# A change to a kernel

A Trainium2 kernel in raw Bass. Each change is traced through the code before it is run; then its result is given, and at the end why.

## The inputs

The reference program's inputs, by name, type and shape:

~~~text
x: float32 [4, 256, 256]
fside_BxSxS_0: float32 [4, 256, 256]
cond_512: float32 [4, 64]
L0_cond_w: float32 [256]
L0_cond_u: float32 [256]
L0_ffn_gate_w: float32 [8, 256]
L0_ffn_w1: float32 [8, 512, 256]
L0_ffn_w2: float32 [8, 256, 512]
L0_ffn_w3: float32 [8, 512, 256]
L1_cond_w: float32 [256]
L1_cond_u: float32 [256]
L1_ffn_Wg: float32 [256, 8]
L1_ffn_W1: float32 [8, 256, 352]
L1_ffn_W3: float32 [8, 256, 352]
L1_ffn_W2: float32 [8, 352, 256]
L1_ffn_sw1: float32 [256, 352]
L1_ffn_sw3: float32 [256, 352]
L1_ffn_sw2: float32 [352, 256]
L2_cond_w: float32 [256]
L2_cond_u: float32 [256]
L2_ffn_w_gate: float32 [704, 256]
L2_ffn_w_up: float32 [704, 256]
L2_ffn_w_down: float32 [256, 704]
L2_ffn_up_reorder_index: int32 [256]
L2_ffn_down_reorder_index: int32 [704]
L3_cond_w: float32 [256]
L3_cond_u: float32 [256]
L3_ffn_gate_w: float32 [1024, 256]
L3_ffn_up_w: float32 [1024, 256]
L3_ffn_down_w: float32 [256, 1024]
~~~

## The kernel

This version passes the check below. Parts that the changes do not touch are left out, as marked.

~~~python
import concourse.bass as bass
from concourse import mybir
from contextlib import ExitStack
FP32 = mybir.dt.float32
BF16 = mybir.dt.bfloat16
I32 = mybir.dt.int32
U32 = mybir.dt.uint32
ALU = mybir.AluOpType
ACT = mybir.ActivationFunctionType
AX = mybir.AxisListType
P = 128
BATCH, TIME, CH = 4, 256, 256
TOK = BATCH * TIME
TILES = TOK // P
KT = CH // P
LAYERS = 4
E = 8
GROUPS = KT * BATCH
F0, F1, F2, F3 = 512, 352, 704, 1024
J0, J1, J2, J3 = 4, 3, 6, 8
CAP = TOK // E
T0 = (2 * TOK + E * (P - 1)) // P + 1
T1 = TILES + E
# ... lines 24 to 33 left out
def program(nc, x_in, side_in, cond_in, wu_in, gw0_in, w1_0_in, w3_0_in, w2_0_in, gw1_in, w1_1_in, w3_1_in,
            w2_1_in, gu2_in, down2_in, idx2_in, w3q_in, out):
    ctx = ExitStack()
    with ctx:
        def sb(name, shape, dt=FP32):
            return ctx.enter_context(nc.sbuf_tensor(name, shape, dt))
        def sem(name):
            return ctx.enter_context(nc.semaphore(name))
# ... lines 42 to 45 left out
        big = sb("big", [P, 24576])
        r3 = sb("r3", [P, 6144])
        x_tok = sb("x_tok", [P, TILES, CH])
        ratio = sb("ratio", [P, LAYERS * GROUPS, TIME])
        v_cb = sb("v_cb", [P, GROUPS, TIME])
        ek = sb("ek", [P, GROUPS, TIME])
# ... lines 52 to 57 stand in the diff
        NE1 = E + 1
        a1 = KT * NE1 * F1
        w1_1 = big[:, 0:a1].rearrange("p (k e f) -> p k e f", k=KT, e=NE1)
        w3_1 = big[:, a1:2 * a1].rearrange("p (k e f) -> p k e f", k=KT, e=NE1)
        w2_1 = big[:, 2 * a1:2 * a1 + J1 * NE1 * CH].rearrange("p (k e f) -> p k e f", k=J1, e=NE1)
# ... lines 63 to 72 left out
        c_tok = v_cb[:, :, :].rearrange("p g t -> p (g t)").rearrange("p (t c) -> p t c", t=TILES)
# ... lines 74 to 79 left out
        xg = sb("xg", [P, CH])
# ... lines 81 to 84 left out
        y_b = sb("y_b", [P, CH])
        back_a, back_b = (x[:, :, :].rearrange("p g t -> p (g t)").rearrange("p (t c) -> p t c", t=TILES)
                          for x in (v_cb, ek))
        back1 = w1_1[:, 0, 1:E + 1, :].rearrange("p e f -> p (e f)")[:, 0:TILES * CH]\
            .rearrange("p (t c) -> p t c", t=TILES)
        silu_w, h_w, h_q, q_a, q_b, hT_flat = (big[:, a1 + i * F3:a1 + (i + 1) * F3] for i in range(6))
        hT_w = hT_flat.rearrange("p (j t) -> p j t", j=J3)
        x_a, x_b = (big[:, a1 + 6 * F3 + i * CH:a1 + 6 * F3 + (i + 1) * CH] for i in range(2))
        acc = sb("acc", [P, 2, TIME])
        later = sb("later", [P, 2, TIME + 1])
        ones_row = spare[:, 3 * TIME:4 * TIME]
        rbuf = sb("rbuf", [P, TIME])
        cond = acc[:, 0, :].rearrange("p (b d) -> p b d", b=BATCH)
        wu = sb("wu", [P, 2, LAYERS, KT])
        tf = sb("tf", [P, 4, BATCH])
# ... lines 100 to 110 left out
        row_no = sb("row_no", [P, GU2])
        idx2 = sb("idx2", [P, GU2], I32)
        idx2f = sb("idx2f", [P, GU2])
# ... lines 114 to 127 left out
        qs = sb("qs", [P, 3, 32])
# ... lines 129 to 131 left out
        psH = ctx.enter_context(nc.psum_tensor("psH", [P, 1024], FP32))
        psX = ctx.enter_context(nc.psum_tensor("psX", [P, KT, P], FP32))
        psY = ctx.enter_context(nc.psum_tensor("psY", [P, CH], FP32))
        psR = psA[:, 512:768]
# ... lines 136 to 147 stand in the diff
        dve_step = sem("dve_step")
        tf_sum, tf_exp, w_exp, dec_exp, ek_min, ek_exp, euk_min, euk_exp, sig_done = (sem(n) for n in (
            "tf_summed", "tf_exp", "w_exp", "decay_exp", "k_clamped", "ek_done", "euk_clamped",
            "euk_done", "sigmoid_done"))
        grp_made, grp_turned, grp_kept = sem("wkv_group_made"), sem("wkv_group_transposed"), sem("wkv_group_kept")
        c_made = sem("c_made")
        c_tile_made = sem("c_tile_made")
        cT_turned, cT_kept = sem("cT_transposed"), sem("cT_kept")
        scored, logits_out, exps_in, exps_out, hot_set, ranked, routed = (sem(n) for n in (
            "scored", "scores_read", "exp_args_made", "exps_made", "one_hot_made", "ranked", "routed"))
        scattered0, scattered1 = sem("scattered0"), sem("scattered1")
        gathered, gather_used = [sem(f"gathered_{t}") for t in range(TILES)], sem("gathered_rows_used")
        scan_ready, own_ready, scanned, own_added, fwd_scanned = (sem(n) for n in (
            "wkv_scan_inputs_made", "wkv_own_terms_made", "wkv_scanned", "wkv_own_terms_added", "wkv_forward_scanned"))
        sums_joined = sem("wkv_forward_and_backward_sums_joined")
        bwd_scanned = [scanned, sem("wkv_backward_scanned_k")]
        wq_made, wq_turned, wq_kept = sem("weights_quantised"), sem("weights_transposed"), sem("weights_kept")
        idx2_set = sem("idx2_set")
        out_put = sem("out_stored")
        class Stage:
            def __init__(self, name, up_read=None):
                self.x_in = sem(f"{name}_x_in")
                self.x_copied = sem(f"{name}_x_copied")
                self.xT_ps = sem(f"{name}_xT_ps")
                self.xT_sb = sem(f"{name}_xT_sb")
                self.gate_ps = sem(f"{name}_gate_ps")
                self.up_ps = sem(f"{name}_up_ps")
                self.silu_sb = sem(f"{name}_silu_sb")
                self.h_sb = sem(f"{name}_h_sb")
                self.hT_ps = sem(f"{name}_hT_ps")
                self.hT_sb = sem(f"{name}_hT_sb")
                self.y_ps = sem(f"{name}_y_ps")
                self.y_sb = sem(f"{name}_y_sb")
# ... lines 181 to 186 stand in the diff
            def link(self, instruction):
                self.n += 1
                instruction.then_inc(self.semaphore, 1)
                self.engine.wait_ge(self.semaphore, self.base + self.n)
# ... lines 191 to 205 left out
        def row(tile, i):
            return tile[:, bass.ds(i, 1), :].rearrange("p a t -> p (a t)")
        def ratio_of(layer):
            return ratio[:, layer * GROUPS:(layer + 1) * GROUPS, :].rearrange("p g t -> p (g t)")\
                .rearrange("p (k t c) -> p t k c", k=KT, t=TILES)
        block = ctx.enter_context(nc.Block())
        @block.sync
# ... lines 213 to 219 stand in the diff
            sp.dma_start(idx2[:, :], idx2_in).then_inc(ld_idx2, 16)
            sp.wait_ge(zeros_set, 1)
            for i in range(T0 // TILES):
                sp.dma_start(slots0[i * TOK:(i + 1) * TOK, :].rearrange("(p r) c -> p (r c)", p=P), zeros)\
                  .then_inc(zeros_put, 16)
            sp.dma_start(slots1[0:TOK, :].rearrange("(p r) c -> p (r c)", p=P), zeros).then_inc(zeros_put, 16)
            for src, dst in ((w1_0_in, w1_0), (w3_0_in, w3_0), (w2_0_in, w2_0)):
                sp.dma_start(dst, src).then_inc(ld_w0, 16)
            def load_slots(S, slots, t, turned):
                if turned is not None:
                    sp.wait_ge(S.xT_ps, turned)
                sp.dma_start(xg[:, :], slots[bass.ds(t * P, P), :]).then_inc(S.x_in, 16)
            def store_results(S, ys, t, made):
                sp.wait_ge(S.y_sb, made)
                sp.dma_start(ys[bass.ds(t * P, P), :], y_b[:, :]).then_inc(S.y_out, 16)
            sp.wait_ge(scattered0, 16 * 2 * TILES)
            load_slots(S0, slots0, 0, None)
            load_slots(S0, slots0, 1, 1)
            with sp.Fori(0, T0 - 2) as t:
                load_slots(S0, slots0, t + 2, t + 2)
                store_results(S0, ys0, t, t + 1)
            for t in (T0 - 2, T0 - 1):
# ... lines 242 to 250 stand in the diff
            load_slots(S1, slots1, 0, AHEAD)
            load_slots(S1, slots1, 1, AHEAD + 1)
            with sp.Fori(0, E - 2) as t:
                load_slots(S1, slots1, t + 2, t + AHEAD + 2)
                store_results(S1, ys1, t, t + AHEAD + 1)
            for t in (E - 2, E - 1):
                store_results(S1, ys1, t, t + AHEAD + 1)
            sp.wait_ge(wq_made, U2 + U3 + 2)
            sp.dma_start(rawd2, down2_in[:, 1, :]).then_inc(ld_rawd2[1], 16)
            with sp.Fori(0, TILES) as t:
                sp.wait_ge(S23.y_sb, t + TILES + 1)
                sp.dma_start(out[bass.ds(t * P, P), :], x_tok[:, bass.ds(t, 1), :].rearrange("p a c -> p (a c)"))\
                  .then_inc(out_put, 16)
            sp.wait_ge(out_put, 16 * TILES)
        @block.gpsimd
        def _(pool):
# ... lines 267 to 282 left out
            def gather2(r, dst, semaphore):
                pool.indirect_dma_start(
                    out=dst, out_offset=None, in_=gu2_in,
                    in_offset=bass.IndirectOffsetOnAxis(ap=idx2[:, r:r + 1].bitcast(U32), axis=0)).then_inc(semaphore, 16)
            def wkv_inputs(n, j, g, first=False, meanwhile=()):
                if not first:
                    pool.wait_ge(bwd_scanned[1], n)
                pool.tensor_tensor(scan_in[:, 1, :], row(ek, g), ones_row, ALU.mult).then_inc(scan_ready, 1)
                if not first:
                    pool.wait_ge(bwd_scanned[0], n)
                pool.tensor_tensor(scan_in[:, 0, :], row(ek, g), row(v_cb, g), ALU.mult).then_inc(scan_ready, 1)
                if not first:
                    pool.wait_ge(own_added, n)
                pool.tensor_tensor(own, row(ratio, j), row(v_cb, g), ALU.mult).then_inc(own_ready, 1)
# ... lines 297 to 299 left out
                pool.wait_ge(sums_joined, n + 1)
                pool.tensor_tensor(acc[:, 0, :], acc[:, 0, :], own, ALU.add).then_inc(own_added, 1)
            pool.wait_ge(ek_exp, 1)
# ... lines 303 to 308 stand in the diff
            pool.wait_ge(zeros_put, 16 * (T0 // TILES + 1))
            pool.wait_ge(routed, 1)
            for t in range(TILES):
                for slot in (slot_a, slot_b):
# ... lines 313 to 324 stand in the diff
            pool.wait_ge(S0.y_out, 16 * T0)
            pool.wait_ge(grp_made, LAYERS * GROUPS)
            pool.wait_ge(own_ready, LAYERS * GROUPS)
# ... lines 328 to 340 left out
            for t in range(TILES):
                pool.indirect_dma_start(
                    out=slots1, out_offset=bass.IndirectOffsetOnAxis(ap=slot_w1[:, t:t + 1].bitcast(U32), axis=0),
                    in_=c_tok[:, t, :], in_offset=None).then_inc(scattered1, 16)
# ... lines 345 to 350 left out
            pool.wait_ge(S1.y_out, 16 * E)
# ... lines 352 to 356 left out
            pool.wait_ge(S1.x_copied, TILES)
            for layer in (2, 3):
                with pool.Fori(0, TILES) as t:
                    pool.wait_ge(sig_done, 1 + TILES * (layer - 1) + t + 1)
                    if layer == 3:
                        pool.wait_ge(S23.x_copied, t + 1)
# ... lines 363 to 367 left out
        def _(pe):
            def turn(dst, src, rows=P):
                return pe.transpose(dst, src, ident[0:rows, 0:rows])
            def turn_group(j):
                pe.wait_ge(grp_made, j + 1)
                pe.wait_ge(grp_kept, j)
                for h in range(2):
                    mm = turn(psR[:, h * P:(h + 1) * P], rbuf[:, h * P:(h + 1) * P])
                mm.then_inc(grp_turned, 1)
            cT = [hT_b[:, KT * i:KT * (i + 1), :] for i in range(2)]
            psC = [psA[:, 0:CH].rearrange("p (k t) -> p k t", k=KT), psB[:, 0:CH].rearrange("p (k t) -> p k t", k=KT)]
            def turn_c(layer, c, t):
                n = layer * TILES + t
                pe.wait_ge(c_made, n + 1)
                if t >= 2:
                    pe.wait_ge(cT_kept, n - 1)
                for k in range(KT):
                    mm = turn(psC[t % 2][:, k, :], c[:, t, k * P:(k + 1) * P])
                mm.then_inc(cT_turned, 1)
            def score(layer, t):
                pe.wait_ge(cT_kept, layer * TILES + t + 1)
                for k in range(KT):
                    mm = pe.matmul(psS[:, t, :], cT[t % 2][:, k, :], gw[layer][:, k, :],
                                   start=(k == 0), stop=(k == KT - 1))
                mm.then_inc(scored, 1)
            def rank(layer):
                pe.wait_ge(hot_set, layer + 1)
                mm = pe.matmul(psK[:, :, :], tri[:, :], one_hot[:, :, :], start=True, stop=False)
                for i in range(TILES):
                    n = TILES - i
                    mm = pe.matmul(psK[:, i + 1:TILES + 1, :], ones[:, :],
                                   one_hot[:, i:i + 1, :].to_broadcast([P, n, E]), start=False, stop=(i == TILES - 1))
                mm.then_inc(ranked, 1)
            def x_turn(S, t, ready, first=False):
                ready(t)
                if not first:
                    pe.wait_ge(S.xT_sb, t)
                for k in range(KT):
                    mm = turn(psX[:, k, :], xg[:, k * P:(k + 1) * P])
                mm.then_inc(S.xT_ps, 1)
            def in_product(S, ps, F, weights, done):
                for c in range(0, F, 512):
                    n = min(512, F - c)
                    for k in range(KT):
                        mm = pe.matmul(ps[:, c:c + n], xgT[:, k, :], weights(k, c, n), start=(k == 0), stop=(k == KT - 1))
                mm.then_inc(done, 1)
            def gate_up(S, t, F, wg, wu_, first=False):
# ... lines 415 to 418 left out
                if not first:
                    pe.wait_ge(S.up_read, t)
                in_product(S, psB, F, wu_, S.up_ps)
            def h_turn(S, t, h, F, first=False):
                pe.wait_ge(S.h_sb, t + 1)
                if not first:
                    pe.wait_ge(S.hT_sb, t)
                for j in range((F + P - 1) // P):
                    n = min(P, F - j * P)
                    mm = turn(psH[0:n, j * P:(j + 1) * P], h[:, j * P:j * P + n])
                mm.then_inc(S.hT_ps, 1)
            def down(S, t, hT, F, wd, first=False):
                pe.wait_ge(S.hT_sb, t + 1)
                if not first:
                    pe.wait_ge(S.y_sb, t)
                J = (F + P - 1) // P
                for j in range(J):
                    n = min(P, F - j * P)
                    mm = pe.matmul(psY[:, :], hT[0:n, j, :], wd(j, n), start=(j == 0), stop=(j == J - 1))
                mm.then_inc(S.y_ps, 1)
            pe.wait_ge(consts, 9)
            pe.wait_ge(grp_made, 1)
            for h in range(2):
                mm = turn(psR[:, h * P:(h + 1) * P], rbuf[:, h * P:(h + 1) * P])
            mm.then_inc(grp_turned, 1)
            turn_group(1)
            pe.wait_ge(ld_gate, 32)
# ... lines 446 to 465 left out
            pe.wait_ge(ld_w0, 48)
# ... lines 467 to 478 left out
            def turn_unit2(u, first=False):
# ... lines 480 to 482 left out
                for k in range(KT):
                    for r in range(2):
                        mm = turn(psW[:, 2 * k + r, :], wq[:, r * CH + k * P:r * CH + (k + 1) * P])
                mm.then_inc(wq_turned, 1)
# ... lines 487 to 492 left out
            step0(T0 - 2, lambda: turn_unit2(0, first=True))
            step0(T0 - 1, lambda: turn_unit2(1), last=True)
            h_turn(S0, T0 - 1, h_b, F0)
# ... lines 496 to 507 stand in the diff
                for k in range(4):
                    mm = turn(psW[:, k, :], wq[:, k * P:(k + 1) * P])
                mm.then_inc(wq_turned, 1)
# ... lines 511 to 515 left out
            def turn_last2(i):
                pe.wait_ge(wq_made, U2 + U3 + i + 1)
                pe.wait_ge(wq_kept, U2 + U3 + i)
                for k in range(KT if i == 0 else J2):
                    cols = min(P, F2 - k * P)
                    dst = psW[0:cols, k, :] if k < 4 else psR[0:cols, (k - 4) * P:(k - 3) * P]
                    mm = turn(dst, wq[:, k * P:k * P + cols])
                mm.then_inc(wq_turned, 1)
            def shared(t):
                pe.wait_ge(S1.x_copied, t + 1)
            def expert(t):
# ... lines 527 to 535 stand in the diff
                gate_up(S1, t, F1, *w1e(e_in))
                if not last:
                    x_turn(S1, t + 1, ready)
                down(S1, t - 1, hT_b, F1, wd1(e_down), first=first)
                if unit is not None:
                    turn_unit3(unit)
                if rest is not None:
                    turn_last2(rest)
            step1(1, 0, 0, shared, 0, first=True)
# ... lines 545 to 551 stand in the diff
            assert U3 == AHEAD + E
            step1(AHEAD + E, 0, E, shared_late, U3 - 1)
            for t in range(U3 + 1, T1 - 1):
# ... lines 555 to 561 left out
            L3 = (F3, lambda k, c, n: gate3[:, k, c:c + n], lambda k, c, n: up3[:, k, c:c + n],
                  lambda j, n: down3[0:n, j, :])
            def tile_ready(t):
                pe.wait_ge(S23.x_copied, t + 1)
# ... lines 566 to 570 left out
            def up(t, layer, first=False):
                if not first:
                    pe.wait_ge(S23.up_read, t)
# ... lines 574 to 588 left out
                step(t, (L2, L2, L2))
            step(TILES - 1, (L2, L2, L3))
            step(TILES, (L2, L3, L3))
# ... lines 592 to 600 stand in the diff
                act.wait_ge(grp_turned, n + 1)
                act.activation(ratio[:, bass.ds(j, 1), :].rearrange("p a t -> p (a t)"), psR, ACT.Copy)\
                   .then_inc(grp_kept, 1)
            def keep_cT(layer, t):
# ... lines 605 to 611 left out
            def keep_xT(S, t, first=False):
                act.wait_ge(S.xT_ps, t + 1)
                if not first:
                    act.wait_ge(S.up_ps, t)
                act.activation(xgT[:, :, :], psX[:, :, :], ACT.Copy).then_inc(S.xT_sb, 1)
            def silu(S, t, dst, F, first=False):
                act.wait_ge(S.gate_ps, t + 1)
                if not first:
                    act.wait_ge(S.up_read, t)
                act.activation(dst[:, 0:F], psA[:, 0:F], ACT.Silu).then_inc(S.silu_sb, 1)
            def keep_hT(S, t, hT, F, first=False):
                act.wait_ge(S.hT_ps, t + 1)
                if not first:
                    act.wait_ge(S.y_ps, t)
                full, rest = F // P, F % P
                done = act.activation(hT[:, 0:full, :].rearrange("p j t -> p (j t)"), psH[:, 0:full * P], ACT.Copy)
                if rest:
                    done = act.activation(hT[0:rest, full, :], psH[0:rest, full * P:(full + 1) * P], ACT.Copy)
                done.then_inc(S.hT_sb, 1)
            act.wait_ge(tf_sum, 1)
            act.activation(tf[:, 1, :], tf[:, 0, :], ACT.Exp, scale=-1.0).then_inc(tf_exp, 1)
            act.activation(wu[:, 0, :, :], wu[:, 0, :, :], ACT.Exp).then_inc(w_exp, 1)
# ... lines 634 to 645 stand in the diff
                if b < BATCH:
                    for k in range(KT):
                        keep_group(KT * b + k, k * BATCH + b)
# ... lines 649 to 658 stand in the diff
            def keep_y(S, t, stored):
                act.wait_ge(S.y_ps, t + 1)
                if stored is not None:
                    act.wait_ge(S.y_out, 16 * stored)
                act.activation(y_b[:, :], psY[:, :], ACT.Copy).then_inc(S.y_sb, 1)
# ... lines 664 to 681 left out
            keep_hT(S0, T0 - 1, hT_b, F0)
            keep_y(S0, T0 - 1, T0 - 1)
            for u in range(2, U2):
                keep_unit2(u)
# ... lines 686 to 697 stand in the diff
                act.wait_ge(wq_turned, U2 + i + 1)
                act.activation(r3[:, 0:4096].rearrange("p (m f) -> p m f", f=F3)[:, :, bass.ds(i * P, P)], psW[:, :, :],
                               ACT.Copy).then_inc(wq_kept, 1)
            def keep_down3(r, c):
                act.wait_ge(wq_turned, U2 + TILES + 2 * r + c + 1)
                act.activation(down3[:, 4 * c:4 * c + 4, r * P:(r + 1) * P], psW[:, :, :], ACT.Copy).then_inc(wq_kept, 1)
            def keep_last2(i):
                act.wait_ge(wq_turned, U2 + U3 + i + 1)
                if i == 0:
                    done = act.activation(gu2[:, :, (GU2 - 1) * P:GU2 * P], psW[:, 0:KT, :], ACT.Copy)
                else:
                    r, rest = i - 1, F2 % P
                    act.activation(down2[:, 0:4, r * P:(r + 1) * P], psW[:, :, :], ACT.Copy)
# ... lines 711 to 721 stand in the diff
            def step1(t, unit=None, copy=None, keep=None, first=False, last=False):
                keep_hT(S1, t - 1, hT_b, F1, first=first)
                silu(S1, t, silu_b, F1)
# ... lines 725 to 753 left out
            def sigmoid3(t):
                act.wait_ge(c_tile_made, t + 1)
                act.wait_ge(S23.y_sb, t + 1)
                act.activation(row(sig, t), row(x_tok, t), ACT.Sigmoid).then_inc(sig_done, 1)
# ... lines 758 to 764 left out
            with act.Fori(2, TILES - 1) as t:
                step(t, F2, F2, t - 2)
            step(TILES - 1, F2, F3, TILES - 3)
            step(TILES, F2, F3, TILES - 2)
# ... lines 769 to 776 stand in the diff
            link = steps.link
            tt, ts, stt = dve.tensor_tensor, dve.tensor_scalar, dve.scalar_tensor_tensor
            def wkv_group(n, j, g, first=False, reads=None):
# ... lines 780 to 786 left out
                for made, i in enumerate((1, 0)):
# ... lines 788 to 790 left out
                    dve.tensor_tensor_scan(later[:, i, TIME - 1::-1], d_all, backwards[i], 0.0,
                                           ALU.mult, ALU.add).then_inc(bwd_scanned[i], 1)
# ... lines 793 to 797 left out
                stt(acc[:, 0, :], later[:, 0, 1:TIME + 1], d, acc[:, 0, :], ALU.mult, ALU.add).then_inc(sums_joined, 1)
                steps.all()
                link(tt(acc[:, 1, :], acc[:, 1, :], row(ratio, j), ALU.add))
                if alone:
                    dve.wait_ge(own_ready, n + 1)
                    dve.wait_ge(sums_joined, n + 1)
                    tt(acc[:, 0, :], acc[:, 0, :], own, ALU.add).then_inc(own_added, 1)
# ... lines 805 to 811 left out
            def early_group(j, g):
                dve.wait_ge(bwd_scanned[0], j)
                tt(scan_in[:, 0, :], ek[:, g, :], v_cb[:, g, :], ALU.mult).then_inc(scan_ready, 2)
                dve.wait_ge(own_added, j)
                tt(own, ratio[:, j, :], v_cb[:, g, :], ALU.mult).then_inc(own_ready, 1)
                wkv_group(j, j, g, reads=[scan_in[:, 0, :], ek[:, g, :]])
            def make_c(layer, c, sg, t):
                tt(row(c, t).rearrange("p (k c) -> p k c", k=KT), row(sg, t).rearrange("p (k c) -> p k c", k=KT),
                   ratio_of(layer)[:, bass.ds(t, 1), :, :].rearrange("p a k c -> p (a k) c"), ALU.mult)\
                    .then_inc(c_made, 1)
# ... lines 822 to 834 left out
            def route0():
# ... lines 836 to 843 left out
                tt(one_hot[:, 0:TILES, :], hot1, hot2, ALU.add).then_inc(hot_set, 1)
# ... lines 845 to 854 left out
                for hot, v, slot in ((hot1, V[4], slot_a), (hot2, V[5], slot_b)):
                    link(tt(ab, hot, tmp, ALU.mult))
                    reduce_e(v, ab, ALU.add)
                    link(dve.tensor_copy(slot[:, :], v))
                link(tt(cmpt[:, :, :], cnt[0:1, 2, :].rearrange("p (o e) -> p o e", o=1).to_broadcast([1, T0, E]),
                        tile_no[:, :].rearrange("p (t o) -> p t o", o=1).to_broadcast([1, T0, E]), ALU.is_le))
# ... lines 861 to 866 stand in the diff
                    link(tt(tmp, ab, over_e(top), ALU.max))
                    link(ts(tmp, tmp, 0.02, None, ALU.mult))
                    link(tt(keep, diff, tmp, ALU.is_le))
                link(ts(R[9], R[9], 0.0, None, ALU.max))
                link(ts(tmp, hot1, -1.0, 1.0, ALU.mult, ALU.add))
                tt(keep2, keep2, tmp, ALU.mult).then_inc(exps_in, 1)
# ... lines 873 to 878 left out
            def route1():
# ... lines 880 to 885 left out
                tt(R[8], over_e(V[6]), s, ALU.subtract).then_inc(exps_in, 1)
# ... lines 887 to 904 left out
            class Quant:
                def __init__(self, src, dst, a, b, q, size, least):
                    self.src, self.dst, self.a, self.b, self.q = src, dst, a, b, q
                    self.size, self.least, self.blocks = size, least, src.shape[-1] // size
                def scaled(self, dst, src, i):
                    if self.blocks == 1:
                        return ts(dst, src, self.q[:, i, 0:1], None, ALU.mult)
                    per_block = self.q[:, i, 0:self.blocks].rearrange("p (b o) -> p b o", o=1)
                    return tt(dst.rearrange("p (b c) -> p b c", c=self.size), src.rearrange("p (b c) -> p b c", c=self.size),
                              per_block.to_broadcast([P, self.blocks, self.size]), ALU.mult)
                def largest(self):
                    return dve.tensor_reduce(out=self.q[:, 0, 0:self.blocks],
                                             in_=self.src.rearrange("p (b c) -> p b c", c=self.size),
                                             axis=AX.X, op=ALU.max, apply_absolute_value=True)
                def scale(self):
                    q = self.q[:, :, 0:self.blocks]
                    if self.least is None:
                        return ts(q[:, 1, :], q[:, 0, :], 1.0 / FP8_MAX, None, ALU.mult)
                    return ts(q[:, 1, :], q[:, 0, :], 1.0 / FP8_MAX, self.least, ALU.mult, ALU.max)
                def inverse(self):
                    return dve.reciprocal(self.q[:, 2, 0:self.blocks], self.q[:, 1, 0:self.blocks])
                def divided(self):
                    return self.scaled(self.b, self.src, 2)
                def exponent(self):
                    return ts(self.a.bitcast(U32), self.b.bitcast(U32), EXPONENT, None, ALU.bitwise_and)
                def magic(self):
                    return ts(self.a, self.a, MIN_NORMAL, ROUND, ALU.max, ALU.mult)
                def add(self):
                    return tt(self.b, self.b, self.a, ALU.add)
                def subtract(self):
                    return tt(self.b, self.b, self.a, ALU.subtract)
                def result(self):
                    return self.scaled(self.dst, self.b, 1)
            def quantise(z):
                link(z.largest())
                link(z.scale())
                link(z.inverse())
                link(z.divided())
                link(z.exponent())
                link(z.magic())
                link(z.add())
                link(z.subtract())
            QUANT_STEPS = 8
            def make_h(S, t, src, dst, F, first=False):
                dve.wait_ge(S.silu_sb, t + 1)
                dve.wait_ge(S.up_ps, t + 1)
                if not first:
                    dve.wait_ge(S.hT_ps, t)
# ... lines 953 to 966 stand in the diff
            link(ts(tf[:, 2, :], tf[:, 1, :], 0.5, 0.5, ALU.mult, ALU.add))
            link(ts(tf[:, 3, :], tf[:, 1, :], 0.2, 0.8, ALU.mult, ALU.add))
            link(dve.tensor_copy(tfo[:, :].rearrange("p (k b) -> p k b", k=KT),
                                 tf[:, 3:4, :].to_broadcast([P, KT, BATCH])))
            dve.wait_ge(dec_exp, 1)
# ... lines 972 to 985 stand in the diff
            with dve.Fori(1, BATCH) as b:
                steps.enter(b - 1, KT * WKV_STEPS)
                for k in range(KT):
                    wkv_group(KT * b + k, k * BATCH + b, k * BATCH + b)
                dve.wait_ge(grp_kept, KT * b)
                for i in range(TILES // BATCH):
                    make_c(0, c0, sig0, TILES // BATCH * (b - 1) + i)
            steps.leave(BATCH - 1)
            dve.wait_ge(grp_kept, GROUPS)
# ... lines 995 to 1003 stand in the diff
                h0(g - EARLY, first=(g == EARLY))
                wkv_group(GROUPS + g, GROUPS + g, g)
            for layer in (2, 3):
# ... lines 1007 to 1012 left out
            def quant2(u, first=False):
# ... lines 1014 to 1017 left out
                z.result().then_inc(wq_made, 1)
# ... lines 1019 to 1034 left out
            def quant3(u, i, pair):
# ... lines 1036 to 1039 left out
                z.result().then_inc(wq_made, 1)
            def add_y(S, t, tile):
                dve.wait_ge(S.y_ps, t + 1)
                tt(row(x_tok, tile), row(x_tok, tile), psY[:, :], ALU.add).then_inc(S.y_sb, 1)
            def h1(t, first=False):
                make_h(S1, t, silu_b, h_b, F1, first=first).then_inc(S1.h_sb, 1)
# ... lines 1046 to 1056 left out
            for i in range(T1 - U3):
                t = U3 + i
                h1(t)
                if i < 3:
# ... lines 1061 to 1066 left out
                    z = Quant(src, wq[:, 0:w], wt_a[:, 0:w], wt_b[:, 0:w], qs, w, None)
                    quantise(z)
                    dve.wait_ge(wq_turned, U2 + U3 + i)
# ... lines 1070 to 1077 stand in the diff
                    .then_inc(gather_used, 1)
            def x_quant(tile, size, least):
                return Quant(row(c_tok, tile), xg[:, :], x_a, x_b, xs, size, least)
            def h_quant(F, size, least):
                return Quant(h_w[:, 0:F], h_q[:, 0:F], q_a[:, 0:F], q_b[:, 0:F], qs, size, least)
            def make_h23(t, F):
                dve.wait_ge(S23.silu_sb, t + 1)
                dve.wait_ge(S23.up_ps, t + 1)
                tt(h_w[:, 0:F], silu_w[:, 0:F], psB[:, 0:F], ALU.mult).then_inc(S23.up_read, 1)
            X2, X3 = (CH, None), (32, 1e-30)
            H2, H3 = (F2, F2, None), (F3, 32, 1e-30)
            def only_x(t, first=False):
# ... lines 1090 to 1094 left out
                z.result().then_inc(S23.x_copied, 1)
            def h_and_x(t, H, X, tile, tile_y, first=False):
# ... lines 1097 to 1100 left out
                dve.wait_ge(S23.up_read, t + 1)
# ... lines 1102 to 1111 left out
                x.result().then_inc(S23.x_copied, 1)
                if not first:
                    dve.wait_ge(S23.hT_ps, t)
                h.result().then_inc(S23.h_sb, 1)
            def only_h(t, tile_y):
                z = h_quant(*H3)
                make_h23(t, H3[0])
                dve.wait_ge(S23.up_read, t + 1)
                quantise(z)
# ... lines 1121 to 1129 stand in the diff
            h_and_x(0, H2, X2, 2, 0, first=True)
            with dve.Fori(1, TILES - 2) as t:
                steps.enter(t - 1, 2 * QUANT_STEPS)
# ... lines 1133 to 1135 left out
                h_and_x(t, H2, X3, t + 2 - TILES, t - 1)
            h_and_x(TILES, H3, X3, 2, TILES - 1)
            with dve.Fori(TILES + 1, 2 * TILES - 2) as t:
# ... lines 1139 to 1146 stand in the diff
    import concourse.bacc as bacc
    from concourse.bass_utils import run_bass_kernel_spmd
    a = {k: np.asarray(v) for k, v in inputs.items()}
# ... lines 1150 to 1158 left out
    wu = np.stack([np.stack([a[f"L{i}_cond_{n}"].reshape(KT, P) for i in range(LAYERS)]) for n in "wu"])
# ... lines 1160 to 1187 left out
~~~

## The check

Each version is built for the chip and then run in the instruction-level simulator with its race detector on. The run must end, and the outputs must be finite and agree with the reference within bounds. A version can fail by a data race, a semaphore race, a deadlock, NaN or inf, wrong values, a read of memory that it has not written, or a refusal by the build. The simulator fills memory that was never written with NaN and refuses most reads of bytes that still belong to an earlier tile. The race detector takes semaphore waits and drains, with what follows from them, as order. Queue order serves between TensorE's matmuls and transposes, except in the row-tile case below; on another engine it does not order a compute instruction's write after an earlier compute instruction's read, whatever the distance. It also counts as data races, when nothing orders them, two engines on one PSUM bank and 32-partition quadrant, reads included; two matmuls from different row tiles of one tiling mode into one bank and quadrant; and two Pool instructions in which different Q7 cores both read or both write the same 16 partitions, the cores being counted from each operand's start partition. A wait on an engine's compute instruction covers its earlier compute instructions. Most reads of SBUF or PSUM bytes last written under another tensor's name are refused, padding included.

## Change 1, to the kernel above

~~~diff
--- before.py
+++ after.py
@@ -52,6 +52,9 @@
         spare = sb("spare", [P, 2432])
         scan_in = spare[:, 0:2 * TIME].rearrange("p (i t) -> p i t", i=2)
         own = spare[:, 2 * TIME:3 * TIME]
+        BATCH_PARTS = (slice(0, 1), slice(1, BATCH))
+        def by_batch(x):
+            return x.rearrange("p (k b) t -> p k b t", k=KT)
         w1_0 = big[:, 0:8192].rearrange("p (k e f) -> p k e f", k=KT, e=E)
         w3_0 = big[:, 8192:16384].rearrange("p (k e f) -> p k e f", k=KT, e=E)
         w2_0 = big[:, 16384:24576].rearrange("p (k e f) -> p k e f", k=J0, e=E)
@@ -136,12 +139,13 @@
         psW = psH[:, 512:1024].rearrange("p (k c) -> p k c", k=4)
         psS = psB[:, 512:576].rearrange("p (t e) -> p t e", t=TILES)
         psK = psB[:, 768:840].rearrange("p (t e) -> p t e", t=TILES + 1)
-        ld_x, ld_side, ld_small, ld_gate, ld_w0, ld_shared1, ld_w1, ld_idx2 = (sem(n) for n in (
-            "x_loaded", "side_loaded", "small_loaded", "router_loaded", "w0_loaded", "shared1_loaded", "w1_loaded",
+        ld_x, ld_small, ld_gate, ld_w0, ld_shared1, ld_w1, ld_idx2 = (sem(n) for n in (
+            "x_loaded", "small_loaded", "router_loaded", "w0_loaded", "shared1_loaded", "w1_loaded",
             "idx2_loaded"))
         consts, zeros_set, zeros_put, ld_raw2 = (sem(n) for n in (
             "consts_set", "zeros_set", "slots_zeroed", "raw2_gathered"))
         ld_rawd2 = [sem("raw_down2_first_loaded"), sem("raw_down2_second_loaded")]
+        ld_side = [sem("side_first_batch_loaded"), sem("side_loaded")]
         ld_last2 = sem("last_raw2_gathered")
         ld_raw3 = [sem("raw3_loaded_even"), sem("raw3_loaded_odd")]
         pool_step = sem("pool_step")
@@ -181,6 +185,7 @@
                 self.y_out = sem(f"{name}_y_out")
                 self.up_read = sem(f"{name}_up_read") if up_read else self.h_sb
         S0, S1, S23 = Stage("l0"), Stage("l1"), Stage("l23", True)
+        EUK0 = KT * len(BATCH_PARTS)
         class Steps:
             def __init__(self, engine, semaphore):
                 self.engine, self.semaphore, self.base, self.n = engine, semaphore, 0, 0
@@ -213,7 +218,9 @@
         def _(sp):
             sp.dma_start(wu[:, :, :, :], wu_in).then_inc(ld_small, 16)
             sp.dma_start(cond, cond_in).then_inc(ld_small, 16)
-            sp.dma_start(v_cb[:, :, :], side_in).then_inc(ld_side, 16)
+            for i, part in enumerate(BATCH_PARTS):
+                sp.dma_start(by_batch(v_cb[:, :, :])[:, :, part, :], by_batch(side_in)[:, :, part, :])\
+                  .then_inc(ld_side[i], 16)
             sp.dma_start(x_tok[:, :, :], x_in.rearrange("(t p) c -> p t c", p=P)).then_inc(ld_x, 16)
             sp.dma_start(gw[0][:, :, :], gw0_in).then_inc(ld_gate, 16)
             sp.dma_start(gw[1][:, :, :], gw1_in).then_inc(ld_gate, 16)
@@ -242,9 +249,8 @@
                 store_results(S0, ys0, t, t + 1)
             for src, dst in ((w1_1_in, w1_1), (w3_1_in, w3_1), (w2_1_in, w2_1)):
                 sp.dma_start(dst[:, :, 0:1, :], src[:, :, 0:1, :]).then_inc(ld_shared1, 16)
-            for t in range(TILES):
+            for t, e0, e1 in ((0, 1, 2), (2, 2, 3), (4, 3, 4), (TILES - 1, 4, 6), (TILES - 1, 6, 9)):
                 sp.wait_ge(gathered[t], 32)
-            for e0, e1 in ((1, 3), (3, 6), (6, 9)):
                 for src, dst in ((w1_1_in, w1_1), (w3_1_in, w3_1), (w2_1_in, w2_1)):
                     sp.dma_start(dst[:, :, e0:e1, :], src[:, :, e0:e1, :]).then_inc(ld_w1, 16)
             sp.wait_ge(scattered1, 16 * TILES)
@@ -303,6 +309,8 @@
             pool.wait_ge(euk_exp, KT)
             wkv_inputs(0, 0, 0, first=True)
             wkv_inputs(1, BATCH, BATCH)
+            pool.wait_ge(ek_exp, 2)
+            pool.wait_ge(euk_exp, EUK0)
             with pool.Fori(1, BATCH) as b:
                 for k in range(KT):
                     wkv_inputs(KT * b + k, k * BATCH + b, k * BATCH + b)
@@ -313,12 +321,13 @@
                     pool.indirect_dma_start(
                         out=slots0, out_offset=bass.IndirectOffsetOnAxis(ap=slot[:, t:t + 1].bitcast(U32), axis=0),
                         in_=c0[:, t, :], in_offset=None).then_inc(scattered0, 16)
-            pool.wait_ge(euk_exp, LAYERS * KT)
+            pool.wait_ge(euk_exp, EUK0 + KT)
             pool.wait_ge(scattered0, 16 * 2 * TILES)
             pool.wait_ge(idx2_set, 1)
             assert GROUPS - EARLY == U2
             for g in range(EARLY, GROUPS):
                 wkv_inputs(GROUPS + g, GROUPS + g, g, meanwhile=(2 * (g - EARLY), 2 * (g - EARLY) + 1))
+            pool.wait_ge(euk_exp, EUK0 + (LAYERS - 1) * KT)
             for layer in (2, 3):
                 with pool.Fori(0, GROUPS) as g:
                     wkv_inputs(layer * GROUPS + g, layer * GROUPS + g, g)
@@ -496,12 +505,6 @@
             down(S0, T0 - 1, hT_b, F0, wd0(T0 - 1))
             for u in range(2, U2):
                 turn_unit2(u)
-            for t in range(TILES):
-                turn_c(1, c_tok, t)
-                if t > 0:
-                    score(1, t - 1)
-            score(1, TILES - 1)
-            rank(1)
             def turn_unit3(u):
                 pe.wait_ge(wq_made, U2 + u + 1)
                 pe.wait_ge(wq_kept, U2 + u)
@@ -527,9 +530,16 @@
                 pe.wait_ge(S1.x_in, (t - AHEAD) * 16 + 16)
             def shared_late(t):
                 pe.wait_ge(S1.x_copied, t - E + 1)
+            for t in range(TILES):
+                turn_c(1, c_tok, t)
+                if t > 0:
+                    score(1, t - 1)
+                if t == TILES // 2 - 1:
+                    x_turn(S1, 0, shared, first=True)
+            score(1, TILES - 1)
             pe.wait_ge(ld_shared1, 16 * 3)
-            x_turn(S1, 0, shared, first=True)
             gate_up(S1, 0, F1, *w1e(0), first=True)
+            rank(1)
             x_turn(S1, 1, shared)
             def step1(t, e_in, e_down, ready, unit=None, rest=None, first=False, last=False):
                 h_turn(S1, t - 1, h_b, F1, first=first)
@@ -545,7 +555,7 @@
             with pe.Fori(2, AHEAD - 1) as t:
                 step1(t, 0, 0, shared, t - 1)
             step1(AHEAD - 1, 0, 0, expert, AHEAD - 2)
-            pe.wait_ge(ld_w1, 16 * 3 * 3)
+            pe.wait_ge(ld_w1, 16 * 3 * 5)
             with pe.Fori(AHEAD, AHEAD + E - 1) as t:
                 step1(t, t - AHEAD + 1, t - AHEAD, expert, t - 1)
             step1(AHEAD + E - 1, E, E - 1, shared_late, AHEAD + E - 2)
@@ -592,9 +602,20 @@
             with pe.Fori(TILES + 1, 2 * TILES - 1) as t:
                 step(t, (L3, L3, L3))
             up(2 * TILES - 1, L3)
-            for t in (2 * TILES - 2, 2 * TILES - 1):
-                h_turn(S23, t, h_q, F3)
-                down(S23, t, hT_w, F3, L3[3])
+            h_turn(S23, 2 * TILES - 2, h_q, F3)
+            down(S23, 2 * TILES - 2, hT_w, F3, L3[3])
+            for i in range(2):
+                js = range(i * J3 // 2, (i + 1) * J3 // 2)
+                pe.wait_ge(S23.h_sb, 2 * TILES + i)
+                pe.wait_ge(S23.hT_sb, 2 * TILES - 1 + i)
+                for j in js:
+                    mm = turn(psH[:, j * P:(j + 1) * P], h_q[:, j * P:(j + 1) * P])
+                mm.then_inc(S23.hT_ps, 1)
+                pe.wait_ge(S23.hT_sb, 2 * TILES + i)
+                pe.wait_ge(S23.y_sb, 2 * TILES - 1)
+                for j in js:
+                    mm = pe.matmul(psY[:, :], hT_w[:, j, :], L3[3](j, P), start=(j == 0), stop=(j == J3 - 1))
+            mm.then_inc(S23.y_ps, 1)
         @block.scalar
         def _(act):
             def keep_group(n, j):
@@ -634,12 +655,19 @@
             act.wait_ge(w_exp, 1)
             act.activation(dec[:, :], wu[:, 0, :, :].rearrange("p l k -> p (l k)"), ACT.Exp, scale=-1.0)\
                .then_inc(dec_exp, 1)
-            act.wait_ge(ek_min, 1)
-            act.activation(ek[:, :, :], ek[:, :, :], ACT.Exp).then_inc(ek_exp, 1)
-            for i in range(LAYERS * KT):
-                act.wait_ge(euk_min, i + 1)
-                part = ratio[:, i * BATCH:(i + 1) * BATCH, :]
-                act.activation(part, part, ACT.Exp).then_inc(euk_exp, 1)
+            for i, part in enumerate(BATCH_PARTS):
+                act.wait_ge(ek_min, i + 1)
+                x = by_batch(ek[:, :, :])[:, :, part, :]
+                act.activation(x, x, ACT.Exp).then_inc(ek_exp, 1)
+                for k in range(KT):
+                    act.wait_ge(euk_min, i * KT + k + 1)
+                    x = ratio[:, k * BATCH + part.start:k * BATCH + part.stop, :]
+                    act.activation(x, x, ACT.Exp).then_inc(euk_exp, 1)
+            def exp_euk(layer):
+                for k in range(KT):
+                    act.wait_ge(euk_min, EUK0 + (layer - 1) * KT + k + 1)
+                    x = ratio[:, (layer * KT + k) * BATCH:(layer * KT + k + 1) * BATCH, :]
+                    act.activation(x, x, ACT.Exp).then_inc(euk_exp, 1)
             act.wait_ge(ld_x, 16)
             act.activation(sig0[:, :, :], x_tok[:, :, :], ACT.Sigmoid).then_inc(sig_done, 1)
             for b in range(BATCH + 1):
@@ -649,10 +677,13 @@
                 if b > 0:
                     for t in (2 * b - 2, 2 * b - 1):
                         keep_cT(0, t)
+            exp_euk(1)
             act.wait_ge(exps_in, 1)
             act.activation(rt0[:, 10:12, :, :], rt0[:, 8:10, :, :], ACT.Exp, scale=-1.0).then_inc(exps_out, 1)
             with act.Fori(GROUPS, GROUPS + EARLY) as j:
                 keep_group(j, j)
+            for layer in range(2, LAYERS):
+                exp_euk(layer)
             keep_xT(S0, 0, first=True)
             silu(S0, 0, silu_b, F0, first=True)
             keep_xT(S0, 1)
@@ -686,12 +717,19 @@
             def sigmoid_x(t, semaphore, n):
                 act.wait_ge(semaphore, n)
                 act.activation(sig[:, t, :], x_tok[:, t, :], ACT.Sigmoid).then_inc(sig_done, 1)
+            def copy_x1(t):
+                act.wait_ge(c_made, TILES + t + 1)
+                act.activation(xg[:, :], row(c_tok, t), ACT.Copy).then_inc(S1.x_copied, 1)
             for t in range(TILES):
                 sigmoid_x(t, gather_used, t + 1)
                 if t > 1:
                     keep_cT(1, t - 2)
+                if t == TILES // 2:
+                    copy_x1(0)
+                    keep_xT(S1, 0, first=True)
             for t in (TILES - 2, TILES - 1):
                 keep_cT(1, t)
+            copy_x1(1)
             act.wait_ge(exps_in, 2)
             act.activation(rt1[:, 10, :, :], rt1[:, 8, :, :], ACT.Exp, scale=-1.0).then_inc(exps_out, 1)
             def keep_gu3(i):
@@ -711,11 +749,6 @@
                     act.activation(down2[:, 4, r * P:(r + 1) * P], psR[:, 0:P], ACT.Copy)
                     done = act.activation(down2[0:rest, 5, r * P:(r + 1) * P], psR[0:rest, P:2 * P], ACT.Copy)
                 done.then_inc(wq_kept, 1)
-            def copy_x1(t):
-                act.activation(xg[:, :], row(c_tok, t), ACT.Copy).then_inc(S1.x_copied, 1)
-            copy_x1(0)
-            keep_xT(S1, 0, first=True)
-            copy_x1(1)
             silu(S1, 0, silu_b, F1, first=True)
             keep_xT(S1, 1)
             copy_x1(2)
@@ -769,8 +802,12 @@
             step(TILES + 1, F3, F3, TILES - 1)
             with act.Fori(TILES + 2, 2 * TILES - 1) as t:
                 step(t, F3, F3)
-            for t in (2 * TILES - 2, 2 * TILES - 1):
-                keep_hT(S23, t, hT_w, F3)
+            keep_hT(S23, 2 * TILES - 2, hT_w, F3)
+            act.wait_ge(S23.y_ps, 2 * TILES - 1)
+            for i in range(2):
+                act.wait_ge(S23.hT_ps, 2 * TILES + i)
+                c = slice(i * F3 // 2, (i + 1) * F3 // 2)
+                act.activation(hT_w.rearrange("p j t -> p (j t)")[:, c], psH[:, c], ACT.Copy).then_inc(S23.hT_sb, 1)
         @block.vector
         def _(dve):
             steps = Steps(dve, dve_step)
@@ -861,6 +898,7 @@
                 link(dve.tensor_reduce(out=eid_f[:, :], in_=cmpt[:, :, :], axis=AX.X, op=ALU.add))
                 link(ts(eid_f[:, :], eid_f[:, :], float(E - 1), None, ALU.min))
                 dve.tensor_copy(eid[:, :], eid_f[:, :]).then_inc(routed, 1)
+                clamp_euk(1)
                 link(stt(ab, s, -1.0, s, ALU.mult, ALU.max))
                 for top, keep, diff in ((V[0], keep1, R[8]), (V[1], keep2, R[9])):
                     link(tt(diff, over_e(top), s, ALU.subtract))
@@ -953,14 +991,18 @@
                 return tt(dst[:, 0:F], src[:, 0:F], psB[:, 0:F], ALU.mult)
             dve.wait_ge(ld_small, 32)
             dve.tensor_reduce(out=tf[:, 0, :], in_=cond, axis=AX.X, op=ALU.add).then_inc(tf_sum, 1)
-            dve.wait_ge(ld_side, 16)
-            ts(ek[:, :, :], v_cb[:, :, :], 30.0, None, ALU.min).then_inc(ek_min, 1)
+            for i, part in enumerate(BATCH_PARTS):
+                dve.wait_ge(ld_side[i], 16)
+                ts(by_batch(ek[:, :, :])[:, :, part, :], by_batch(v_cb[:, :, :])[:, :, part, :], 30.0, None, ALU.min)\
+                    .then_inc(ek_min, 1)
+                for k in range(KT):
+                    g = slice(k * BATCH + part.start, k * BATCH + part.stop)
+                    ts(ratio[:, g, :], v_cb[:, g, :], wu[:, 1, 0, k:k + 1], 30.0, ALU.add, ALU.min).then_inc(euk_min, 1)
             def clamp_euk(layer):
                 for k in range(KT):
                     g = layer * GROUPS + k * BATCH
                     ts(ratio[:, g:g + BATCH, :], v_cb[:, k * BATCH:(k + 1) * BATCH, :], wu[:, 1, layer, k:k + 1], 30.0,
                        ALU.add, ALU.min).then_inc(euk_min, 1)
-            clamp_euk(0)
             dve.wait_ge(tf_exp, 1)
             link(ts(tf[:, 1, :], tf[:, 1, :], 1.0, None, ALU.add))
             link(dve.reciprocal(tf[:, 1, :], tf[:, 1, :]))
@@ -972,14 +1014,7 @@
             link(tt(decay[:, :].rearrange("p (l b) -> p l b", b=BATCH),
                     dec[:, :].rearrange("p (l o) -> p l o", o=1).to_broadcast([P, LAYERS * KT, BATCH]),
                     tf[:, 2:3, :].to_broadcast([P, LAYERS * KT, BATCH]), ALU.mult))
-            for layer in range(1, LAYERS):
-                clamp_euk(layer)
             dve.wait_ge(consts, 9)
-            dve.wait_ge(ld_idx2, 16)
-            link(ts(row_no[:, :], row_no[:, :], float(F2), float(F2), ALU.is_ge, ALU.mult))
-            link(dve.tensor_copy(idx2f[:, :], idx2[:, :]))
-            link(tt(idx2f[:, :], idx2f[:, :], row_no[:, :], ALU.add))
-            dve.tensor_copy(idx2[:, :], idx2f[:, :]).then_inc(idx2_set, 1)
             wkv_group(0, 0, 0, first=True)
             wkv_group(1, BATCH, BATCH)
             dve.wait_ge(sig_done, 1)
@@ -995,9 +1030,16 @@
             for t in range(TILES - TILES // BATCH, TILES):
                 make_c(0, c0, sig0, t)
             route0()
-            dve.wait_ge(euk_exp, LAYERS * KT)
+            dve.wait_ge(ld_idx2, 16)
+            link(ts(row_no[:, :], row_no[:, :], float(F2), float(F2), ALU.is_ge, ALU.mult))
+            link(dve.tensor_copy(idx2f[:, :], idx2[:, :]))
+            link(tt(idx2f[:, :], idx2f[:, :], row_no[:, :], ALU.add))
+            dve.tensor_copy(idx2[:, :], idx2f[:, :]).then_inc(idx2_set, 1)
+            dve.wait_ge(euk_exp, EUK0 + KT)
             for g in range(EARLY):
                 early_group(GROUPS + g, g)
+            for layer in range(2, LAYERS):
+                clamp_euk(layer)
             def h0(t, first=False):
                 make_h(S0, t, silu_b, h_b, F0, first=first).then_inc(S0.h_sb, 1)
             for g in range(EARLY, GROUPS):
@@ -1070,8 +1112,6 @@
                     z.result().then_inc(wq_made, 1)
                 if i > 0:
                     add_y(S1, t - 1, t - 1 - E)
-            add_y(S1, T1 - 1, TILES - 1)
-            dve.wait_ge(S1.y_sb, T1)
             def combine1(t):
                 dve.wait_ge(gathered[t], 48)
                 stt(x_tok[:, t, :], back1[:, t, :], V[7][:, t:t + 1], x_tok[:, t, :], ALU.mult, ALU.add)\
@@ -1121,9 +1161,25 @@
                 dve.wait_ge(S23.hT_ps, t)
                 z.result().then_inc(S23.h_sb, 1)
                 add_y(S23, t - 1, tile_y)
+            def last_h(t, tile_y):
+                make_h23(t, F3)
+                dve.wait_ge(S23.up_read, t + 1)
+                half = F3 // 2
+                for i in range(2):
+                    c = slice(i * half, (i + 1) * half)
+                    z = Quant(h_w[:, c], h_q[:, c], q_a[:, c], q_b[:, c], qs, 32, 1e-30)
+                    quantise(z)
+                    if i == 0:
+                        dve.wait_ge(S23.hT_ps, t)
+                    z.result().then_inc(S23.h_sb, 1)
+                    if i == 0:
+                        add_y(S23, t - 1, tile_y)
+            dve.wait_ge(S1.y_sb, T1 - 1)
             for t in range(TILES // 2):
                 combine1(t)
             only_x(0, first=True)
+            add_y(S1, T1 - 1, TILES - 1)
+            dve.wait_ge(S1.y_sb, T1)
             for t in range(TILES // 2, TILES):
                 combine1(t)
             only_x(1)
@@ -1139,8 +1195,8 @@
                 steps.enter(t - TILES - 1, 2 * QUANT_STEPS)
                 h_and_x(t, H3, X3, t + 2 - TILES, t - 1 - TILES)
             steps.leave(TILES - 3)
-            for t in (2 * TILES - 2, 2 * TILES - 1):
-                only_h(t, t - 1 - TILES)
+            only_h(2 * TILES - 2, TILES - 3)
+            last_h(2 * TILES - 1, TILES - 2)
             add_y(S23, 2 * TILES - 1, TILES - 1)
 def kernel(**inputs):
     import numpy as np
~~~

### Trace

1. The hunks in order:
 - `BATCH_PARTS`, `by_batch`: new views of `v_cb`, `ek` and `side_in`.
 - `ld_side` becomes two semaphores; `EUK0` = 2*2 = 4; the side load is split in two.
 - SP: `ld_w1` loads in five pieces, after `gathered` 0, 2, 4, 7, 7.
 - Pool: waits on `ek_exp` and `euk_exp` recounted.
 - PE: layer 1 turns and scores interleaved with `x_turn(S1, 0)`; `rank(1)` after `gate_up(S1, 0)`; `ld_w1` count 240; last S23 tile in halves.
 - ACT: exponentials split and moved; `copy_x1` moved and given a `c_made` wait; last `keep_hT` in halves.
 - DVE: clamps split and moved, `idx2` block moved, new `last_h`, and `add_y(S1, T1 - 1, TILES - 1)` moved behind `only_x(0)`.

2. Side load. Part 0 is b=0 for both k, part 1 is b=1..3. DVE waits `ld_side[i]` 16 before reading each part, so no wait counts two DMAs. The partition stays dim 0 of the SBUF view. ACT and DVE take patterns [128, 2, 1 or 3, 256], fp32 in SBUF, whose inner two dims are contiguous.

3. Do the `euk` counts agree? DVE increments `euk_min` to 2 (part 0), 4 (part 1), 6 (layer 1, in `route0`), 8 and 10 (layers 2 and 3). ACT waits i*2+k+1 = 1..4, then 4+(layer-1)*2+k+1 = 5..10. Each wait matches the slice it exponentiates. Pool waits 2 before groups g=0 and g=4, both in part 0. It waits `ek_exp` 2 and `euk_exp` 4 before b=1, then 6, then 4+3*2 = 10 before layers 2 and 3. The counts agree.

4. DVE dropped its wait for every `euk_exp`. Does it read `ratio` of layer 2 too early? `early_group` covers layer 1 only and waits 6. For layers 2 and 3 the inputs come from Pool instructions issued after `pool.wait_ge(euk_exp, EUK0 + (LAYERS - 1) * KT)`. The `own_ready` or `scan_ready` waits carry that order to DVE; `wkv_group`'s first waits are left out. `clamp_euk(2)` and `clamp_euk(3)` read `v_cb` before the gathers overwrite it, since Pool first waits `grp_made` 32, a later DVE increment.

5. Is there a cycle around `exp_euk`? ACT runs `exp_euk(1)` after the layer 0 `keep_cT`s and before waiting `exps_in` 1. DVE clamps layer 1 after `routed` and before `exps_in`. ACT then keeps the early groups, and DVE clamps layers 2 and 3 after making them. Neither side waits on something behind its own position. `idx2_set` now follows `route0`. Pool waits for it after the scatters, which need only `routed`, so it is reached.

6. SP weight pieces: experts 1, 2, 3, 4-5, 6-8 cover 1..8. That is 5*3 DMAs, 240 in all, and PE waits `16 * 3 * 5`. The destinations lie in `big`, which SP's last `store_results(S0, ...)` frees; the gathers of the 32 count land in `v_cb` and `ek`. The third gather, to 48, needs `S1.y_out`, which SP produces after these waits, so it cannot satisfy them.

7. Early `x_turn(S1, 0)`. ACT at t=4 waits `c_made` 9, writes `xg`, increments `S1.x_copied`, then waits `xT_ps` 1 and copies `psX`. PE issues `x_turn` after `turn_c` 3 and `score` 2. ACT needs `cT_turned` for tile 2 by then, which PE has given. `copy_x1(1)` follows `keep_xT(S1, 0)`, so its overwrite of `xg` comes after the turn read it. `gate_up(S1, 0)` writes columns 0..351 of `psA` and `psB`. `score(1, 7)` had waited for every `cT_kept`, which frees `psC`. `psS` and `psK` sit at columns 512 and up, another bank, and `rank` still waits `hot_set` 2. Nothing is left open here.

8. Last S23 tile, t=15. DVE increments `h_sb` to 16 and 17. PE waits 16 and 17, with `hT_sb` 15 and 16 before the turns. ACT waits `y_ps` 15, then `hT_ps` 16 and 17, and gives `hT_sb` 16 and 17. The halves of `psH` are 2 KiB each. `y_ps` becomes 16 once, and the last `add_y` waits 16. `qs` is reused for the second half while the first `result()` reads row 1. The linked `largest()` writes row 0, and its wait covers the earlier `result()` before `scale()` writes row 1. DVE's `S23.hT_ps` 15 wait protects both halves of `h_q`. This closes.

9. DVE tail of layer 1. Formerly `add_y(S1, 15, 7)` waited `S1.y_ps` 16 and then `S1.y_sb` 16 before anything of S23. Now the order is `dve.wait_ge(S1.y_sb, T1 - 1)`, i.e. 15, then `combine1` for 0..3, `only_x(0, first=True)`, and only then `add_y`. In x_tok, tiles 0..3 are disjoint from tile 7. Is `psY` overwritten early? `down(S23, 0)` needs `S23.h_sb` from `h_and_x(0)`, which follows `add_y` and its `y_sb` 16 wait on DVE, so `psY` is safe.

10. What does `only_x(0)` write? `x_quant` names `xg`, `x_a`, `x_b` and `xs`. `xg` was last read by `x_turn(S1, 15)`, issued in the step before `down(S1, 14)`, so `y_sb` 15 covers it. For `x_a` and `x_b` the columns matter. `a1` = 2*9*352 = 6336, and 6*F3 = 6144. So `x_a` = `big[12480:12736]` and `x_b` = `big[12736:12992]`. `w2_1` starts at 2*a1 = 12672, and its k=0, e=0 block, the shared expert's, is 12672..12927. `x_a` overlaps it by 64 columns and `x_b` by 192.

11. Does PE still read that block? U3 = AHEAD + E, and the tiles from U3 on are shared, with expert index 0. The last step issues `h_turn(14)`, `gate_up(15)` and `down(14)`; `h_turn(15)` and `down(15)` follow. `down(15)` reads `wd1` of e=0, j=0, hence columns 12672..12927 of `big`. `y_sb` 15 proves `down(14)` and what came before it, so `gate_up(15)`'s read of `w3_1` is covered, but not `down(15)`.

12. Could another wait inside `only_x(0)`'s chain cover `down(15)`? `combine1` waits `gathered[t]` 48, which comes from `S1.y_out` 16*8, expert tiles only. `c_tile_made` comes from Pool after `S1.x_copied` 8 and the sigmoids. ACT may reach those sigmoids after `keep_hT(S1, 15)`, but that gives `hT_sb` 16, which comes before `down(15)`. The completion signals of `down(15)` are `S1.y_ps` 16 and the later `y_sb` 16, and both DVE waits for them now stand behind `only_x(0)`. The bodies of `only_x`, parts of Pool and the ACT tail are left out; no printed line there waits `y_ps` 16. `quantise` writes `x_b` in `divided()` and `x_a` in `exponent()`, unordered with PE's read.

13. Forecast: counts and progress hold, and the tail of S23 is sound. The fault met first is DVE writing `x_a`/`x_b` over the shared expert's `w2_1` while `down(S1, 15)` may read it. The race detector should report that whatever the timing. The remaining doubt is an unseen wait in the omitted lines.

Verdict before the run: it fails with a data race (chance of passing: 10 in 100).

### Result

The version failed with a data race.

~~~text
RaceCondition: Single-core race (core 0)
WRITE(big) without proper synchronization with prior op READ(big) which is PE instruction #754, but this WRITE is only synchronized with PE instructions through #753.
Prior Instruction I-1700 :  PE Matmult wait:S[l1_y_sb]>=15 out=[dt.float32@psY_set:[[256, 128], [1, 256]]] in=[dt.float32@big_set+12672:[[24576, 128], [1, 256]], dt.float32@hT_b_set:[[512, 128], [1, 128]]] start_tensor_calc=True stop_tensor_calc=False tile_size=(128, 128) tile_position=(0, 0) 
Current Instruction I-3802 : DVE TensorScalarPtr wait:S[dve_step]>=375 out=[dt.float32@big_set+12736:[[24576, 128], [1, 256]]] in=[dt.float32@v_cb_set:[[2048, 128], [1, 256]], dt.float32@xs_set+64:[[96, 128], [1, 1]]] op0=AluOpType.mult reverse0=False op1=AluOpType.bypass reverse1=False apply_transpose=False is_tensor_scalar_addr=False is_scalar_tensor_tensor=False is_tensor_tensor_scan=False negate_second_output=False  update:S[dve_step]++1
~~~

## Trying a fix

Steps 10 to 12 found this: PE #754 is `down(S1, 15)` reading `big` from 12672; I-3802 is `divided()` in `only_x(0)`, writing `x_b` at 12736. The scratch needs columns that PE reads no later than #753; moving it keeps the new order.

~~~diff
--- before.py
+++ after.py
@@ -91,7 +91,7 @@
         back1 = w1_1[:, 0, 1:E + 1, :].rearrange("p e f -> p (e f)")[:, 0:TILES * CH]\
             .rearrange("p (t c) -> p t c", t=TILES)
-        silu_w, h_w, h_q, q_a, q_b, hT_flat = (big[:, a1 + i * F3:a1 + (i + 1) * F3] for i in range(6))
+        silu_w, h_w, h_q, q_a, q_b, hT_flat = (big[:, a1 + 2 * CH + i * F3:a1 + 2 * CH + (i + 1) * F3] for i in range(6))
         hT_w = hT_flat.rearrange("p (j t) -> p j t", j=J3)
-        x_a, x_b = (big[:, a1 + 6 * F3 + i * CH:a1 + 6 * F3 + (i + 1) * CH] for i in range(2))
+        x_a, x_b = (big[:, a1 + i * CH:a1 + (i + 1) * CH] for i in range(2))
         acc = sb("acc", [P, 2, TIME])
         later = sb("later", [P, 2, TIME + 1])
~~~

`x_a` and `x_b` become columns 6336 to 6847, inside `w3_1`, whose last read in `gate_up(S1, 15)` precedes #754. Only `hT_flat`, now 11968 to 12991, meets `w2_1`; ACT first writes it after `h_and_x(0)`, behind `S1.y_sb` 16. The whole span and all counts stay. The risk is a left-out use of these columns, or another race in the early `only_x(0)` that this one hid. Chance of passing: 84 in 100.

The patched version passed the check.

The run confirms that the moved views close the race and that nothing behind it fails; the patched version was not run on a chip. The patch cures the fault and adds no wait: `only_x(0)` still precedes the last `add_y` of layer 1, so no part of the change is given up. That no left-out line uses these columns in conflict was assumed, and the check found none.

## Why change 1 failed

The deciding rule, which the check states and the message applies, is that a write must be synchronised with another engine's earlier read. The Trainium skill's overview page agrees that engines meet only through semaphores and calls unsynced access to the same memory a real hazard. Before the change, the last `add_y` of layer 1 and `dve.wait_ge(S1.y_sb, T1)` stood ahead of all S23 scratch writes by DVE. A chip could multiply by overwritten weights; not run.

The trace in hindsight. Steps 10 and 11 decided it, the column arithmetic and the finding that `y_sb` 15 does not cover `down(15)`, and both hold. The message shows the overlap for `x_b`; the 64 columns of `x_a` rest on the arithmetic alone.

Step 12 rested partly on left-out bodies of `only_x`, Pool and the ACT tail; the message settles that no wait there covers the read. Step 5 is inexact where it says that the scatters need only `routed`: Pool also waits `zeros_put` before them, a wait that the change leaves as it was. Step 4 left `wkv_group`'s first waits open, and step 6 placed the first gathers in `v_cb` and `ek` from the printed views `back_a` and `back_b`, without a printed gather call. The patched version keeps every wait and count of the change and passed, so the check found nothing in those places or in the S23 tail of step 8.

To carry over. When a wait is lowered or moved later so that work can start before an engine's last tile, compute the column range of each scratch view that work writes. Compare it with what the last tile still reads or writes, including weights under another view of the same tensor. Where they overlap, either waits or drains, with what follows from them, must still put the new work behind the last tile's access, or the scratch must move, as here, to columns where they do.
